# A change to a kernel

A Trainium2 kernel in raw Bass. Each change is traced through the code before it is run; then its result is given, and at the end why.

## The inputs

From the reference program:

~~~python
kernel_name = 'mk_adj_preln_d4_adj_r2_8f47ef'
~~~

The reference program's inputs, by name, type and shape:

~~~text
x: float32 [16, 512, 128]
adj: float32 [512, 512]
L0_gnn_W1: float32 [256, 128]
L0_gnn_b1: float32 [256]
L0_gnn_g1: float32 [256]
L0_gnn_be1: float32 [256]
L0_gnn_W2: float32 [128, 256]
L0_gnn_b2: float32 [128]
L0_gnn_g2: float32 [128]
L0_gnn_be2: float32 [128]
L1_gnn_Wg0: float32 [128, 128]
L1_gnn_bg0: float32 [128]
L1_gnn_Wg1: float32 [128, 128]
L1_gnn_bg1: float32 [128]
L1_gnn_Wih: float32 [4, 512, 128]
L1_gnn_Whh: float32 [4, 512, 128]
L1_gnn_bih: float32 [4, 512]
L1_gnn_bhh: float32 [4, 512]
L2_gnn_alpha_train: float32 [512]
L2_gnn_w: float32 [128, 128]
L2_gnn_d: float32 [128]
L2_gnn_fc_in_w: float32 [128, 128]
L2_gnn_fc_in_b: float32 [128]
L3_gnn_W1: float32 [128, 256]
L3_gnn_W2: float32 [256, 512]
L3_gnn_W3: float32 [512, 128]
~~~

## The kernel

This version passes the check below. Parts that the changes do not touch are left out, as marked.

~~~python
import numpy as np
STAGES = 9
def graph_stack_kernel(nc, d):
    import concourse.bass as bass
    from concourse import mybir
    from concourse.alu_op_type import AluOpType as ALU
    from contextlib import ExitStack, contextmanager
    from math import comb
    ACT = mybir.ActivationFunctionType
    AX = mybir.AxisListType
    f32, f32r = mybir.dt.float32, mybir.dt.float32r
    B, N, D = d["x"].shape
    P = 128
    NT = N // P
    C1 = d["L0_gnn_W1"].shape[0] // P
# ... lines 16 to 20 left out
    STEPS = 8
    DT = 1.0 / STEPS
    PAIRS = B // 2
    QUADS = B // 4
# ... lines 25 to 32 left out
    def as_f32(ap):
        return ap.bitcast(f32)
    def products(out, w, m, first, last):
        nc.tensor.matmul(out, w[0], m[0], start=first, stop=False)
        nc.tensor.matmul(out, w[0], m[1], start=False, stop=False)
        return nc.tensor.matmul(out, w[1], m[0], start=False, stop=last)
    with ExitStack() as top:
        def sb(ctx, name, shape, dt=f32):
            return ctx.enter_context(nc.sbuf_tensor(name, shape, dt))
# ... lines 42 to 45 left out
        def sem(ctx, name):
            in_stage.append(nc.alloc_semaphore(name=name, num=windows[0][len(in_stage)]))
            return in_stage[-1]
# ... lines 49 to 55 left out
        bank = [top.enter_context(nc.psum_tensor(f"bank{i}", [P, 512], f32)) for i in range(8)]
# ... lines 57 to 80 left out
        def wait_apart(eng, semaphore, value):
            eng.wait_ge(semaphore, value)
            for engine, passed in s_passed:
                if engine is eng:
                    eng.sem_inc(passed, 1)
# ... lines 86 to 108 left out
        def ln_rstd(dve, ln, q):
# ... lines 110 to 115 left out
            nc.vector.scalar_tensor_tensor(out=shift[:], in0=mv[:, :, :, 0], scalar=-1.0, in1=rstd[:],
                                           op0=ALU.mult, op1=ALU.mult).then_inc(ln.rstd_ready, 1)
# ... lines 118 to 125 left out
        def ln_split(eng, ln, s, q, used=None, used_at=None):
# ... lines 127 to 131 left out
            eng.tensor_tensor(HN[s][1][:], XN[s][:], as_f32(HN[s][0][:]), ALU.subtract).then_inc(ln.ready[s], 1)
# ... lines 133 to 136 left out
        def ln_first_stats(dve, ln):
            for s in range(2):
                dve.sem_inc(ln.ready[s], 1)
# ... lines 140 to 143 left out
        def ln_taken(eng, ln):
# ... lines 145 to 150 left out
            for semaphore, n in counts:
                eng.sem_inc(semaphore, n)
# ... lines 153 to 179 left out
        W2T = sb2(l0, "W2T", [P, C1, D])
        H1 = sb(l0, "H1", [P, C1, B, N])
# ... lines 182 to 190 left out
        with stage() as c:
# ... lines 192 to 218 left out
            s_hi = sem(c, "weight_hi_ready")
            s_lo = sem(c, "weight_lo_ready")
# ... lines 221 to 239 left out
            def _(sp):
                def load_x(q):
                    return sp.dma_start(X[:, 4 * q:4 * q + 4], d["x"][4 * q:4 * q + 4].rearrange("b (t p) f -> p b t f", p=P))
                sp.dma_start(A, d["adj"].rearrange("(t p) n -> p t n", p=P)).then_inc(s_A, 16)
                load_x(0).then_inc(s_x0, 16)
                srcs = {"bih": d["L1_gnn_bih"], "bhh": d["L1_gnn_bhh"]}
                for name in ("bih", "bhh"):
                    a, n = rows[name]
                    sp.dma_start(vrows[a:a + n, :], srcs[name].rearrange("l (g p) -> (l g) p", p=P)).then_inc(s_vec, 16)
                for name, key in (("b1", "L0_gnn_b1"), ("g1", "L0_gnn_g1"), ("be1", "L0_gnn_be1"), ("b2", "L0_gnn_b2"),
                                  ("g2", "L0_gnn_g2"), ("be2", "L0_gnn_be2"), ("bg1", "L1_gnn_bg1"),
                                  ("alpha", "L2_gnn_alpha_train"), ("d", "L2_gnn_d"), ("fcb", "L2_gnn_fc_in_b")):
                    a, n = rows[name]
                    sp.dma_start(vrows[a:a + n, :], d[key].rearrange("(r p) -> r p", p=P)).then_inc(s_vec, 16)
                sp.dma_start(wih, d["L1_gnn_Wih"].rearrange("l (g p) k -> p l g k", p=P)).then_inc(s_lw, 16)
                sp.dma_start(whh, d["L1_gnn_Whh"].rearrange("l (g p) k -> p l g k", p=P)).then_inc(s_lw, 16)
                for q in range(1, QUADS):
                    load_x(q).then_inc(s_x, 16)
                sp.dma_start(adj[:], d["adj"].rearrange("(t p) n -> p t n", p=P)).then_inc(s_x, 16)
                sp.dma_start(w_n[:], d["L2_gnn_w"]).then_inc(s_x, 16)
                sp.dma_start(fc_n[:], d["L2_gnn_fc_in_w"]).then_inc(s_x, 16)
            @block.scalar
            def _(act):
# ... lines 263 to 282 left out
                for j, (tiles, dst) in enumerate(w_jobs):
                    act.wait_ge(s_tr, j + 1)
                    nc.scalar.activation(dst[0], bank[4 + j % W_BANKS][:, 0:P * len(tiles)], ACT.Copy).then_inc(s_hi, 1)
            @block.gpsimd
            def _(pool):
                nc.gpsimd.memset(ident[:], 0.0).then_inc(s_const, 1)
                nc.gpsimd.memset(ones[:], 1.0).then_inc(s_const, 1)
                nc.gpsimd.memset(eps_col[:], EPS).then_inc(s_const, 1)
                pool.wait_ge(s_const, 3)
                nc.gpsimd.affine_select(out=ident[:], in_=ident[:], compare_op=ALU.not_equal, fill=1.0, base=0,
                                        pattern=[[-1, P]], channel_multiplier=1).then_inc(s_const, 1)
            @block.tensor
            def _(pe):
# ... lines 296 to 318 left out
                for j, (tiles, dst) in enumerate(w_jobs):
                    if j == 3:
                        pe.wait_ge(s_vecs, 1)
                    if j >= W_BANKS:
                        pe.wait_ge(s_lo, j - W_BANKS + 1)
# ... lines 324 to 327 left out
            def _(dve):
# ... lines 329 to 331 left out
                nc.vector.tensor_reduce(rowsum[:], A, AX.X, ALU.add).then_inc(s_sum, 1)
# ... lines 333 to 336 left out
                nc.vector.tensor_reduce(diag[:], diag_blocks[:], AX.X, ALU.add).then_inc(s_sum, 1)
                for u in range(NT):
                    dve.wait_ge(s_AThi, u + 1)
                    nc.vector.tensor_reduce(colsum[:, u:u + 1], bank[u][:], AX.X, ALU.add).then_inc(s_sum, 1)
                dve.wait_ge(s_sum, 3 + NT)
                nc.vector.scalar_tensor_tensor(out=deg[:], in0=rowsum[:], scalar=1.0, in1=colsum[:],
                                               op0=ALU.add, op1=ALU.add).then_inc(s_sum, 1)
                dve.wait_ge(s_sum, 4 + NT)
                nc.vector.tensor_tensor(deg[:], deg[:], diag[:], ALU.subtract).then_inc(s_deg, 1)
                for u in range(NT):
                    dve.wait_ge(s_AThi, u + 1)
                    nc.vector.tensor_tensor(AT[1][:, u], bank[u][:], as_f32(AT[0][:, u]), ALU.subtract).then_inc(s_ATlo, 1)
# ... lines 349 to 357 left out
                for t in range(NT):
                    nc.vector.tensor_scalar(A[:, t], A[:, t], dinv[:, t:t + 1], None, ALU.mult).then_inc(s_scaled, 1)
# ... lines 360 to 364 left out
                nc.vector.tensor_tensor(lstm_bias[:], vec[:, a:a + 4 * SKIPS], vec[:, b:b + 4 * SKIPS], ALU.add).then_inc(s_vecs, 1)
# ... lines 366 to 369 left out
                nc.vector.tensor_scalar(bias_g1[:], bank[5][:], col("bg1"), None, ALU.mult).then_inc(s_bc, 1)
# ... lines 371 to 377 left out
                for j, (tiles, dst) in enumerate(w_jobs):
                    dve.wait_ge(s_hi, j + 1)
                    nc.vector.tensor_tensor(dst[1], bank[4 + j % W_BANKS][:, 0:P * len(tiles)], as_f32(dst[0]),
                                            ALU.subtract).then_inc(s_lo, 1)
                ln_first_split(dve, ln)
                dve.wait_ge(s_x, 16 * (QUADS + 2))
        if STAGES >= 1:
            with stage() as c:
# ... lines 386 to 396 left out
                def _(pe):
                    def agg(q, s):
                        pe.wait_ge(ln.ready[s], q + 2)
                        aggregate(bank[s][:], HN[s], AhT).then_inc(s_agg, 1)
                    def pair(q, first, left):
                        for s in range(2):
                            b = 2 * q + s
                            pe.wait_ge(s_alo, b + 1)
                            for h in range(C1):
                                pe.wait_ge(s_h1, C1 * b + h + 1)
                                products(bank[2 + 2 * s + h][:], (W1T[0][:, h * P:(h + 1) * P], W1T[1][:, h * P:(h + 1) * P]),
                                         (AG[s][0][:], AG[s][1][:]), True, True).then_inc(s_w1, 1)
                            if left:
                                agg(q + 1, s)
                    agg(0, 0)
                    agg(0, 1)
                    all_pairs(pe, pair)
                @block.scalar
                def _(act):
# ... lines 416 to 418 left out
                    def h1(q, s):
                        b = 2 * q + s
                        for h in range(C1):
                            wait_apart(act, s_w1, C1 * b + h + 1)
                            out = H1[:, h, bass.ds(b, 1)].rearrange("p a n -> p (a n)")
# ... lines 424 to 437 left out
                    act.sem_inc(s_h1, FREE)
# ... lines 439 to 447 left out
                def _(pool):
                    ln_split_all(pool, ln, s_agg)
                @block.vector
                def _(dve):
                    def agg_lo(q, s):
                        dve.wait_ge(s_ahi, 2 * q + s + 1)
                        nc.vector.tensor_tensor(AG[s][1][:], bank[s][:], as_f32(AG[s][0][:]), ALU.subtract).then_inc(s_alo, 1)
                    def h1_stats(q, s):
                        b = 2 * q + s
                        for h in range(C1):
                            dve.wait_ge(s_h1, FREE + C1 * b + h + 1)
                            nc.vector.bn_stats(st1[:, h, bass.ds(b, 1)].rearrange("p a k -> p (a k)"),
                                               H1[:, h, bass.ds(b, 1)].rearrange("p a n -> p (a n)"))
# ... lines 461 to 471 left out
                    ln_taken(dve, ln)
                    ln_stats(dve, ln, 1)
                    ln_rstd(dve, ln, 1)
                    agg_lo(0, 0)
                    ln_stats(dve, ln, 2)
                    agg_lo(0, 1)
# ... lines 478 to 488 stand in the diff
                s_sc = sem(c, "bn1_scale_ready")
                s_y = sem(c, "bn1_applied")
                s_hi = sem(c, "bn1_hi_ready")
                s_lo = sem(c, "bn1_lo_ready")
                s_lo1 = sem(c, "bn1_lo_second_ready")
                s_w2 = sem(c, "w2_done")
                s_o = sem(c, "out2_ready")
                block = c.enter_context(nc.Block())
                @block.scalar
                def _(act):
# ... lines 499 to 525 stand in the diff
                        last = nc.vector.bn_aggr(bn[:, h], st1[:, h].rearrange("p b k -> p (b k)"))
                    last.then_inc(s_mv, 1)
                    dve.wait_ge(s_std, 1)
                    nc.vector.reciprocal(bn_rstd[:, 0:C1], bn_std[:, 0:C1]).then_inc(s_sc, 1)
                    dve.wait_ge(s_sc, 1)
                    g, be = rows["g1"][0], rows["be1"][0]
                    nc.vector.tensor_tensor(bn_scale[:, 0:C1], bn_rstd[:, 0:C1], vec[:, g:g + C1], ALU.mult).then_inc(s_sc, 1)
                    dve.wait_ge(s_sc, 2)
# ... lines 534 to 577 stand in the diff
                Y2 = [sb(c, f"Y2_{s}", [P, N]) for s in range(4)]
                s_mv = sem(c, "bn2_mv_ready")
                s_std = sem(c, "bn2_std_ready")
                s_sc = sem(c, "bn2_scale_ready")
                s_y = sem(c, "bn2_applied")
                s_t = sem(c, "bn2_transposed")
# ... lines 584 to 587 left out
                def _(act):
                    act.wait_ge(s_mv, 1)
                    nc.scalar.activation(bn_std[:, C1:C1 + 1], bn[:, C1, 1:2], ACT.Sqrt, bias=eps_col[:]).then_inc(s_std, 1)
                    act.wait_ge(s_sc, 4)
                    def normed(i):
                        for s in range(4):
                            b = 4 * i + s
                            wait_apart(act, s_t, b + 1)
                            nc.scalar.activation(Y2[s][:], H1[:, 0, bass.ds(b, 1)].rearrange("p a n -> p (a n)"), ACT.Identity,
                                                 bias=bn_shift[:, C1:C1 + 1], scale=bn_scale[:, C1:C1 + 1]).then_inc(s_y, 1)
                    with act.Fori(0, QUADS - 1) as i:
                        normed(i)
                    ln_std(act, ln, 0)
                    normed(QUADS - 1)
                    ln_apply(act, ln, 0, 0)
                    ln_apply(act, ln, 1, 0)
                @block.tensor
                def _(pe):
                    pe.sem_inc(s_t, 4)
                    with pe.Fori(0, QUADS) as i:
                        for s in range(4):
                            b = 4 * i + s
                            pe.wait_ge(s_y, b + 1)
                            pe.wait_ge(s_x, b + 1)
                            for t in range(NT):
                                last = nc.tensor.transpose(bank[s][:, t * P:(t + 1) * P], Y2[s][:, t * P:(t + 1) * P], ident[:])
                            last.then_inc(s_t, 1)
                @block.vector
                def _(dve):
                    dve.sem_inc(s_x, 4)
# ... lines 618 to 621 left out
                    nc.vector.tensor_tensor(bn_scale[:, C1:C1 + 1], bn_rstd[:, C1:C1 + 1], col("g2"), ALU.mult).then_inc(s_sc, 1)
                    dve.wait_ge(s_sc, 2)
                    nc.vector.tensor_tensor(bn_shift[:, C1:C1 + 1], bn[:, C1, 0:1], bn_scale[:, C1:C1 + 1], ALU.mult).then_inc(s_sc, 1)
                    dve.wait_ge(s_sc, 3)
                    nc.vector.tensor_tensor(bn_shift[:, C1:C1 + 1], col("be2"), bn_shift[:, C1:C1 + 1], ALU.subtract).then_inc(s_sc, 1)
                    def add(i):
                        for s in range(4):
                            b = 4 * i + s
                            dve.wait_ge(s_t, 4 + b + 1)
                            xb = X[:, bass.ds(b, 1)].rearrange("p a t f -> p (a t f)")
                            nc.vector.tensor_tensor(xb, bank[s][:], xb, ALU.add).then_inc(s_x, 1)
                    add(0)
                    dve.wait_ge(s_x, 4 + 2)
                    ln_first_stats(dve, ln)
                    add(1)
                    ln_rstd(dve, ln, 0)
                    with dve.Fori(0, QUADS - 2) as i:
                        add(i + 2)
                    ln_first_split(dve, ln)
        l0.close()
        if STAGES >= 2:
            H = sb2(l1, "H", [P, B, N])
            with stage() as c:
                AG = [sb2(c, f"AG1_{s}", [P, N]) for s in range(2)]
# ... lines 646 to 665 left out
                def _(pe):
# ... lines 667 to 678 left out
                    def wg1(q, s):
                        pe.wait_ge(s_a2lo, 2 * q + s + 1)
                        pe.wait_ge(s_t2, 2 * q + s + 1)
                        products(bank[6 + s][:], (Wg1[0][:], Wg1[1][:]), (AG2[s][0][:], AG2[s][1][:]), True, True).then_inc(s_g1, 1)
# ... lines 683 to 699 left out
                def _(act):
# ... lines 701 to 703 left out
                    def h1_hi(q, s):
                        act.wait_ge(s_t1, 2 * q + s + 1)
                        nc.scalar.activation(G1[s][0][:], T1[s][:], ACT.Relu).then_inc(s_h1hi, 1)
# ... lines 707 to 709 left out
                    def H_hi(q, s):
                        b = 2 * q + s
                        wait_apart(act, s_t2, 2 + b + 1)
                        nc.scalar.activation(H[0][:, bass.ds(b, 1)].rearrange("p a n -> p (a n)"), T2[s][:], ACT.Relu).then_inc(s_Hhi, 1)
# ... lines 714 to 743 left out
                def _(pool):
                    ln_split_all(pool, ln, s_a1)
                @block.vector
                def _(dve):
                    def agg1_lo(q, s):
                        dve.wait_ge(s_a1hi, 2 * q + s + 1)
                        nc.vector.tensor_tensor(AG[s][1][:], bank[s][:], as_f32(AG[s][0][:]), ALU.subtract).then_inc(s_a1lo, 1)
                    def t1(q, s):
                        dve.wait_ge(s_g0, 2 * q + s + 1)
                        nc.vector.tensor_tensor(T1[s][:].rearrange("p t f -> p (t f)"), bank[2 + s][:],
                                                bias_g0[:].rearrange("p t f -> p (t f)"), ALU.add).then_inc(s_t1, 1)
# ... lines 755 to 758 left out
                    def agg2_lo(q, s):
                        dve.wait_ge(s_a2hi, 2 * q + s + 1)
                        nc.vector.tensor_tensor(AG2[s][1][:], bank[4 + s][:], as_f32(AG2[s][0][:]), ALU.subtract).then_inc(s_a2lo, 1)
                    def t2(q, s):
                        dve.wait_ge(s_g1, 2 * q + s + 1)
                        nc.vector.tensor_tensor(T2[s][:], bank[6 + s][:], bias_g1[:], ALU.add).then_inc(s_t2, 1)
# ... lines 765 to 792 left out
                    dve.sem_inc(s_t2, 2)
# ... lines 794 to 842 left out
        if STAGES >= 3:
            with stage() as c:
# ... lines 845 to 884 left out
                def _(act):
# ... lines 886 to 901 left out
                    for s in range(2):
                        act.sem_inc(s_gate[s], 4)
# ... lines 904 to 906 left out
                def _(dve):
                    def new_cell(w, i, t, s):
                        done = 4 + w.gates(i, t)
                        c_, i_, f_, g_ = (v[:, 0:w.CC] for v in (cell[s], gate[s][I_], gate[s][F_], gate[s][G_]))
                        if t == 0:
                            dve.wait_ge(s_gate[s], done + 2)
                            nc.vector.tensor_tensor(c_, i_, g_, ALU.mult).then_inc(s_cell[s], 1)
                        else:
# ... lines 915 to 917 left out
                            nc.vector.tensor_tensor(inp[s][:, 0:w.CC], i_, g_, ALU.mult).then_inc(s_dve[s], 1)
                            dve.wait_ge(s_dve[s], w.sums0 + (w.p - 1) * i + t)
                            nc.vector.tensor_tensor(c_, c_, inp[s][:, 0:w.CC], ALU.add).then_inc(s_cell[s], 1)
                    def new_h(w, i, t, s):
                        dve.wait_ge(s_th[s], w.done(i, t) + 1)
                        nc.vector.tensor_tensor(hf[s][:, 0:w.CC], gate[s][O_][:, 0:w.CC], th[s][:, 0:w.CC], ALU.mult).then_inc(s_hf[s], 1)
                    def split_h(w, i, t, s):
                        hi, lo = (w.columns(H[part], i, t, s) if t == w.p - 1 else w.view(hs[s][part]) for part in range(2))
                        dve.wait_ge(s_hf[s], 2 * w.done(i, t) + 3)
                        nc.vector.tensor_copy(hi, w.view(hf[s])).then_inc(s_hf[s], 1)
                        dve.wait_ge(s_hf[s], 2 * w.done(i, t) + 4)
                        nc.vector.tensor_tensor(lo, w.view(hf[s]), as_f32(hi), ALU.subtract).then_inc(s_h[s], 1)
                    def turn(w, i):
                        for n, (t, s) in enumerate(w.steps):
                            step_before = prior(w, i, n)
                            place = 1 if w.p == 1 else 0 if t == 0 and s == 0 else 2
# ... lines 934 to 943 left out
                    for s in range(2):
                        dve.sem_inc(s_h[s], 1)
                        dve.sem_inc(s_hf[s], 2)
# ... lines 947 to 949 left out
        if STAGES >= 2:
            with stage() as c:
                SLOTS = 8
                BY_VECTOR = (0, 2, 5)
                Y = [sb(c, f"Yl1_{s}", [P, N]) for s in range(SLOTS)]
# ... lines 955 to 958 left out
                def join(eng, g, s):
                    b = SLOTS * g + s
                    eng.wait_ge(s_t, b + 1)
                    eng.tensor_tensor(Y[s][:], as_f32(H[0][:, bass.ds(b, 1)]).rearrange("p a n -> p (a n)"),
                                      as_f32(H[1][:, bass.ds(b, 1)]).rearrange("p a n -> p (a n)"), ALU.add).then_inc(s_y[s], 1)
                @block.gpsimd
                def _(pool):
                    with pool.Fori(0, B // SLOTS) as g:
                        for s in range(SLOTS):
                            if s not in BY_VECTOR:
                                join(nc.gpsimd, g, s)
                @block.tensor
                def _(pe):
                    pe.sem_inc(s_t, SLOTS)
                    with pe.Fori(0, B // SLOTS) as g:
                        for s in range(SLOTS):
                            b = SLOTS * g + s
                            pe.wait_ge(s_y[s], g + 1)
                            pe.wait_ge(s_x, b + 1)
                            for t in range(NT):
                                last = nc.tensor.transpose(bank[s][:, t * P:(t + 1) * P], Y[s][:, t * P:(t + 1) * P], ident[:])
                            last.then_inc(s_t, 1)
                @block.vector
                def _(dve):
                    def add(g, s):
                        b = SLOTS * g + s
                        dve.wait_ge(s_t, SLOTS + b + 1)
                        xb = X[:, bass.ds(b, 1)].rearrange("p a t f -> p (a t f)")
                        nc.vector.tensor_tensor(xb, bank[s][:], xb, ALU.add).then_inc(s_x, 1)
                    def batches(g, more):
                        for s in range(SLOTS):
                            add(g, s)
                            if s == 1:
                                join(nc.vector, g, 5)
                            if s == 3 and more:
                                join(nc.vector, g + 1, 0)
                            if s == 5 and more:
                                join(nc.vector, g + 1, 2)
                    dve.sem_inc(s_x, SLOTS)
                    join(nc.vector, 0, 0)
                    join(nc.vector, 0, 2)
                    with dve.Fori(0, B // SLOTS - 1) as g:
                        batches(g, True)
                    batches(B // SLOTS - 1, False)
        l1.close()
        KB = 3
        KI = (STEPS + KB) // KB
        assert KB * KI == STEPS + 1
        if STAGES >= 4:
            l2 = top.enter_context(ExitStack())
            PT = sb2(l2, "PT", [P, NT, N])
            P2T = sb2(l2, "P2T", [P, NT, N])
            P3T = sb2(l2, "P3T", [P, NT, N])
            Ms = sb2(l2, "Ms", [P, KB, KI, D])
            bias_w = sb(l2, "bias_w", [P, NT, KI, D])
            with stage() as c:
                Pn = sb(c, "Pn", [P, NT, N])
                Pns = sb2(c, "Pns", [P, NT, N])
                alpha_half = sb(c, "alpha_half", [P, NT])
                diag_col = sb(c, "diag_col", [P, NT])
                d_col = sb(c, "d_col", [P, 1])
                wT = sb(c, "wT", [P, D])
                wTd = sb(c, "wTd", [P, D])
                fcb_all = sb(c, "fcb_all", [P, P])
# ... lines 1023 to 1028 stand in the diff
                p2pair = sb(c, "p2pair", [P, NT, 2])
                s_sig = sem(c, "l2_alpha_ready")
                s_v = sem(c, "l2_columns_ready")
                s_Pn = sem(c, "P_rows_ready")
                s_wt = sem(c, "l2_w_transposed")
                s_wts = sem(c, "l2_w_columns_ready")
# ... lines 1035 to 1040 stand in the diff
                s_PTlo = sem(c, "PT_lo_ready")
                s_Pnhi = sem(c, "Pn_hi_ready")
                s_Pnlo = sem(c, "Pn_lo_ready")
                s_pow = sem(c, "P_power_tile_done")
                s_powhi = sem(c, "P_power_hi_ready")
                s_powlo = sem(c, "P_power_lo_ready")
                s_p1 = sem(c, "p1_ready")
                s_p2 = sem(c, "p2_done")
                s_mhi = sem(c, "M_hi_ready")
                s_b = sem(c, "bias_parts_ready")
                ln = LN(c, "first_l2")
                block = c.enter_context(nc.Block())
                def place(j):
# ... lines 1054 to 1059 stand in the diff
                    nc.scalar.activation(alpha_half[:], vec[:, a:a + NT], ACT.Sigmoid).then_inc(s_sig, 1)
                    act.wait_ge(s_Pn, NT + 1)
                    for t in range(NT):
                        nc.scalar.activation(Pns[0][:, t], Pn[:, t], ACT.Copy).then_inc(s_Pnhi, 1)
                    for u in range(NT):
                        act.wait_ge(s_PT, u + 1)
                        nc.scalar.activation(PT[0][:, u], bank[u][:], ACT.Copy).then_inc(s_PThi, 1)
                    ln_std(act, ln, 0)
                    for n in range(2 * NT):
                        act.wait_ge(s_pow, n + 1)
                        m, u = power(n)
                        nc.scalar.activation(m[0][:, u], bank[u][:], ACT.Copy).then_inc(s_powhi, 1)
                        if 1 <= n <= 2:
                            ln_apply(act, ln, n - 1, 0)
                    act.wait_ge(s_m, STEPS + 1)
                    nc.scalar.activation(Ms[0][:], M[:], ACT.Copy).then_inc(s_mhi, 1)
                @block.tensor
                def _(pe):
# ... lines 1078 to 1085 left out
                    for i in range(STEPS + 1):
                        pe.wait_ge(s_q, i + 1)
# ... lines 1088 to 1090 left out
                        nc.tensor.matmul(fr[:, 0:D], fc_n[:], Q[:, i], start=True, stop=True)
                        nc.tensor.matmul(fr[:, D:2 * D], fcb_all[:], Q[:, i], start=True, stop=True).then_inc(s_F, 1)
                        if 1 <= i < STEPS:
                            nc.tensor.matmul(bank[4][:, 0:D], Q[:, i], Q[:, 1], start=True, stop=True).then_inc(s_weff, 1)
                        if i >= 1:
# ... lines 1096 to 1110 left out
                            for k in range(NT):
                                last = products(bank[u][:], (Pns[0][:, k, u * P:(u + 1) * P], Pns[1][:, k, u * P:(u + 1) * P]),
# ... lines 1113 to 1115 left out
                def _(dve):
                    nc.vector.tensor_scalar(fcb_all[:], ones[:], col("fcb"), None, ALU.mult)
                    nc.vector.tensor_copy(Q[:, 0], ident[:]).then_inc(s_q, 1)
                    nc.vector.tensor_scalar(d_col[:], col("d"), 0.0, 1.0, ALU.max, ALU.min).then_inc(s_v, 1)
                    dve.wait_ge(s_sig, 1)
                    nc.vector.tensor_scalar(alpha_half[:], alpha_half[:], 0.5 * DT, None, ALU.mult).then_inc(s_v, 1)
                    dve.wait_ge(s_v, 2)
                    nc.vector.tensor_scalar(diag_col[:], alpha_half[:], -1.0, 1.0 - DT, ALU.mult, ALU.add).then_inc(s_v, 1)
                    dve.wait_ge(s_wt, 1)
                    nc.vector.tensor_copy(wT[:], bank[4][:, 0:D]).then_inc(s_wts, 1)
                    nc.vector.tensor_scalar(wTd[:], bank[4][:, 0:D], d_col[:], None, ALU.mult).then_inc(s_wts, 1)
                    for t in range(NT):
                        nc.vector.tensor_scalar(Pn[:, t], adj[:, t], alpha_half[:, t:t + 1], None, ALU.mult).then_inc(s_Pn, 1)
                    dve.wait_ge(s_Pn, NT)
                    dve.wait_ge(s_v, 3)
                    for t in range(NT):
                        blk = Pn[:, t, t * P:(t + 1) * P]
                        last = nc.vector.scalar_tensor_tensor(out=blk, in0=ident[:], scalar=diag_col[:, t:t + 1], in1=blk,
                                                              op0=ALU.mult, op1=ALU.add)
                    last.then_inc(s_Pn, 1)
                    dve.wait_ge(s_weff, 1)
                    nc.vector.tensor_scalar(Q[:, 1], bank[4][:, 0:D], DT, None, ALU.mult).then_inc(s_q, 1)
                    for t in range(NT):
                        dve.wait_ge(s_Pnhi, t + 1)
                        nc.vector.tensor_tensor(Pns[1][:, t], Pn[:, t], as_f32(Pns[0][:, t]), ALU.subtract).then_inc(s_Pnlo, 1)
                    for u in range(NT):
                        dve.wait_ge(s_PThi, u + 1)
                        nc.vector.tensor_tensor(PT[1][:, u], bank[u][:], as_f32(PT[0][:, u]), ALU.subtract).then_inc(s_PTlo, 1)
                    for i in range(STEPS + 1):
                        if 1 <= i < STEPS:
                            dve.wait_ge(s_weff, i + 1)
                            nc.vector.tensor_copy(Q[:, i + 1], bank[4][:, 0:D]).then_inc(s_q, 1)
                        dve.wait_ge(s_q, i + 1)
# ... lines 1149 to 1161 stand in the diff
                        if i == 0:
                            nc.vector.tensor_copy(M[:, k, o], fr[:, 0:D])
                        else:
                            nc.vector.scalar_tensor_tensor(out=M[:, k, o], in0=fr[:, 0:D], scalar=float(comb(STEPS, j)), in1=M[:, k, o],
                                                           op0=ALU.mult, op1=ALU.add)
                        nc.vector.tensor_scalar(R[:, k, o], fr[:, D:2 * D], float(comb(STEPS, j)), None, ALU.mult).then_inc(s_m, 1)
                        if i >= 1:
# ... lines 1169 to 1171 left out
                            nc.vector.tensor_tensor(m[1][:, u], bank[u][:], as_f32(m[0][:, u]), ALU.subtract).then_inc(s_powlo, 1)
# ... lines 1173 to 1178 left out
                        if i == STEPS - 2:
# ... lines 1180 to 1182 left out
                            nc.vector.tensor_tensor(p2[:], p2pair[:, :, 0], p2pair[:, :, 1], ALU.add).then_inc(s_b, 1)
                            dve.wait_ge(s_m, i + 1)
                            dve.wait_ge(s_b, 2)
                            for t in range(NT):
                                last = nc.vector.tensor_scalar(bias_w[:, t], R[:, 2], p2[:, t:t + 1], None, ALU.mult)
                            last.then_inc(s_b, 1)
                        if i == STEPS - 1:
                            dve.wait_ge(s_m, i + 1)
                            dve.wait_ge(s_b, 3)
                            for t in range(NT):
                                last = nc.vector.scalar_tensor_tensor(out=bias_w[:, t], in0=R[:, 1], scalar=p1[:, t:t + 1], in1=bias_w[:, t],
                                                                      op0=ALU.mult, op1=ALU.add)
                            last.then_inc(s_b, 1)
                        if i == 2:
                            dve.wait_ge(s_Pn, NT + 1)
                            nc.vector.tensor_reduce(p1[:], Pn[:], AX.X, ALU.add).then_inc(s_p1, 1)
# ... lines 1199 to 1201 left out
                            nc.vector.tensor_tensor(p1s[:, :, 1], p1[:], as_f32(p1s[:, :, 0]), ALU.subtract).then_inc(s_p1, 1)
                    dve.wait_ge(s_m, STEPS + 1)
                    dve.wait_ge(s_b, 4)
                    for t in range(NT):
                        nc.vector.tensor_tensor(bias_w[:, t], bias_w[:, t], R[:, 0], ALU.add)
                    dve.wait_ge(s_mhi, 1)
                    nc.vector.tensor_tensor(Ms[1][:], M[:], as_f32(Ms[0][:]), ALU.subtract)
            with stage() as c:
                Y = [[sb2(c, f"Y{k}_{s}", [P, N]) for k in range(KB)] for s in range(2)]
                WF = sb(c, "WF", [P, KI, 4, NT, D])
# ... lines 1212 to 1230 left out
                def _(pe):
# ... lines 1232 to 1238 left out
                    def w(q, s, begins=None):
                        b = 2 * q + s
                        pe.wait_ge(s_ylo, KB * b + KB)
# ... lines 1242 to 1284 left out
                def _(act):
                    def y_hi(q, s):
                        for k in range(KB):
                            act.wait_ge(s_y, KB * (2 * q + s) + k + 1)
# ... lines 1289 to 1291 left out
                    def z_hi(q, s, h):
                        act.wait_ge(s_we, 2 + NT * (2 * q + s) + NT)
                        nc.scalar.activation(Z[0][:, 2 * h + s], WF[:, KI - 1, 2 * h + s], ACT.Copy).then_inc(s_zhi, 1)
# ... lines 1295 to 1326 left out
                def _(pool):
                    def residual(g, j):
                        pool.wait_ge(s_we, 2 + NT * (4 * g + j) + NT)
                        nc.gpsimd.tensor_tensor(WF[:, 0, j].rearrange("p t f -> p (t f)"), WF[:, 0, j].rearrange("p t f -> p (t f)"),
                                                X[:, bass.ds(4 * g + j, 1)].rearrange("p a t f -> p (a t f)"), ALU.add).then_inc(s_wx, 1)
                    def quad(g, more):
                        for h in range(2):
                            q = 2 * g + h
                            ln_split(pool, ln, 1, q + 1, s_y, KB * (2 * q + 2))
                            if h == 0 or more:
                                ln_split(pool, ln, 0, q + 2, s_y, KB * (2 * q + 3))
                            residual(g, 2 * h)
                            residual(g, 2 * h + 1)
                    ln_taken(pool, ln)
                    ln_split(pool, ln, 0, 1, s_y, KB)
                    with pool.Fori(0, QUADS - 1) as g:
                        quad(g, True)
                    quad(QUADS - 1, False)
                @block.vector
                def _(dve):
                    def y_lo(q, s):
                        for k in range(KB):
                            dve.wait_ge(s_yhi, KB * (2 * q + s) + k + 1)
                            nc.vector.tensor_tensor(Y[s][k][1][:], bank[3 * s + k][:], as_f32(Y[s][k][0][:]), ALU.subtract).then_inc(s_ylo, 1)
                    def w_out(q, s, h):
                        j = 2 * h + s
                        for t in range(NT):
                            dve.wait_ge(s_w, NT * (2 * q + s) + t + 1)
                            nc.vector.tensor_tensor(WF[:, :, j, t], bank[6 + t % 2][:, 0:KI * D].rearrange("p (i f) -> p i f", i=KI),
                                                    bias_w[:, t], ALU.add).then_inc(s_we, 1)
                    def z_lo(g, j):
                        dve.wait_ge(s_zhi, 4 * g + j + 1)
                        nc.vector.tensor_tensor(Z[1][:, j], WF[:, KI - 1, j], as_f32(Z[0][:, j]), ALU.subtract).then_inc(s_z, 1)
                    def quad(g, more):
# ... lines 1361 to 1377 left out
                        for t in range(NT):
                            dve.wait_ge(s_r1, NT * g + t + 1)
                            nc.vector.tensor_tensor(WF[:, 1, :, t], bank[6 + t % 2][:].rearrange("p (b f) -> p b f", b=4), WF[:, 1, :, t],
                                                    ALU.add).then_inc(s_t1, 1)
                            dve.wait_ge(s_z1hi, NT * g + t + 1)
                            nc.vector.tensor_tensor(Z1[1][:, :, t], WF[:, 1, :, t], as_f32(Z1[0][:, :, t]), ALU.subtract).then_inc(s_z1, 1)
# ... lines 1384 to 1386 left out
                        for t in range(NT):
                            dve.wait_ge(s_r2, NT * g + t + 1)
                            nc.vector.tensor_tensor(X[:, bass.ds(4 * g, 4), t], bank[6 + t % 2][:].rearrange("p (b f) -> p b f", b=4),
                                                    WF[:, 0, :, t], ALU.add).then_inc(s_xo, 1)
                    dve.sem_inc(s_we, 2)
                    dve.sem_inc(s_xo, 2)
# ... lines 1393 to 1401 left out
        if STAGES >= 5:
# ... lines 1403 to 1406 left out
            with stage() as c:
# ... lines 1408 to 1415 left out
                s_hi = sem(c, "l3_matrix_hi_ready")
                block = c.enter_context(nc.Block())
                @block.sync
                def _(sp):
                    sp.dma_start(w1f[:], d["L3_gnn_W1"]).then_inc(s_w, 16)
                    sp.dma_start(w2f[:], d["L3_gnn_W2"].rearrange("(t p) n -> p t n", p=P)).then_inc(s_w, 16)
                    sp.dma_start(w3f[:], d["L3_gnn_W3"].rearrange("(t p) n -> p t n", p=P)).then_inc(s_w, 16)
                @block.tensor
                def _(pe):
                    pe.wait_ge(s_sq, NT)
                    for u in range(NT):
                        for t in range(NT):
                            last = nc.tensor.transpose(bank[u][:, t * P:(t + 1) * P], A3[:, t, u * P:(u + 1) * P], ident[:])
                        last.then_inc(s_T, 1)
                @block.gpsimd
                def _(pool):
                    for t in range(NT - 1, NT):
                        nc.gpsimd.tensor_tensor(A3[:, t], adj[:, t], adj[:, t], ALU.mult).then_inc(s_sq, 1)
                @block.scalar
                def _(act):
                    for u in range(NT):
                        act.wait_ge(s_T, u + 1)
                        nc.scalar.activation(WqT[0][:, u], bank[u][:], ACT.Copy).then_inc(s_hi, 1)
                    act.wait_ge(s_w, 48)
                    nc.scalar.activation(W1s[0][:], w1f[:], ACT.Copy).then_inc(s_whi, 1)
                    nc.scalar.activation(W2s[0][:], w2f[:], ACT.Copy).then_inc(s_whi, 1)
                    nc.scalar.activation(W3s[0][:], w3f[:], ACT.Copy).then_inc(s_whi, 1)
                @block.vector
                def _(dve):
                    for t in range(NT - 1):
                        nc.vector.tensor_tensor(A3[:, t], adj[:, t], adj[:, t], ALU.mult).then_inc(s_sq, 1)
                    for u in range(NT):
                        dve.wait_ge(s_hi, u + 1)
                        nc.vector.tensor_tensor(WqT[1][:, u], bank[u][:], as_f32(WqT[0][:, u]), ALU.subtract)
                    dve.wait_ge(s_whi, 3)
                    nc.vector.tensor_tensor(W1s[1][:], w1f[:], as_f32(W1s[0][:]), ALU.subtract)
                    nc.vector.tensor_tensor(W2s[1][:], w2f[:], as_f32(W2s[0][:]), ALU.subtract)
                    nc.vector.tensor_tensor(W3s[1][:], w3f[:], as_f32(W3s[0][:]), ALU.subtract)
            with stage() as c:
# ... lines 1455 to 1569 left out
                def _(act):
# ... lines 1571 to 1575 left out
                    def h1_hi(q, s):
                        for n in range(HB):
                            act.wait_ge(s_h1, HB * (2 * q + s) + n + 1)
                            nc.scalar.activation(GH[s][0][:, 2 * n:2 * n + 2], bank[4 * s + 1 + n][:].rearrange("p (t f) -> p t f", t=2),
                                                 ACT.Relu).then_inc(s_h1hi, 1)
# ... lines 1581 to 1584 left out
                    def h2_hi(q, s):
                        for o in range(H3B):
                            act.wait_ge(s_h2, H3B * (2 * q + s) + o + 1)
                            nc.scalar.activation(H2[s][0][:, o], bank[4 * s + H2BANK[o]][:], ACT.Relu).then_inc(s_h2hi, 1)
# ... lines 1589 to 1633 left out
                def _(pool):
                    ln_split_all(pool, ln, s_u1)
                @block.vector
                def _(dve):
                    def u1_lo(q, s):
                        dve.wait_ge(s_u1hi, 2 * q + s + 1)
                        nc.vector.tensor_tensor(U1[s][1][:], bank[4 * s][:], as_f32(U1[s][0][:]), ALU.subtract).then_inc(s_u1lo, 1)
                    def h1_lo(q, s):
                        for n in range(HB):
                            dve.wait_ge(s_h1hi, HB * (2 * q + s) + n + 1)
                            nc.vector.scalar_tensor_tensor(out=GH[s][1][:, 2 * n:2 * n + 2], in0=bank[4 * s + 1 + n][:].rearrange("p (t f) -> p t f", t=2),
                                                           scalar=0.0, in1=as_f32(GH[s][0][:, 2 * n:2 * n + 2]), op0=ALU.max, op1=ALU.subtract).then_inc(s_h1lo, 1)
                    def u2_lo(q, s):
                        for f in range(H3A):
                            dve.wait_ge(s_u2hi, H3A * (2 * q + s) + f + 1)
                            nc.vector.tensor_tensor(U2[s][1][:, f], bank[4 * s + U2BANK[f]][:], as_f32(U2[s][0][:, f]), ALU.subtract).then_inc(s_u2lo, 1)
                    def h2_lo(q, s):
                        for o in range(H3B):
                            dve.wait_ge(s_h2hi, H3B * (2 * q + s) + o + 1)
                            nc.vector.scalar_tensor_tensor(out=H2[s][1][:, o], in0=bank[4 * s + H2BANK[o]][:], scalar=0.0,
                                                           in1=as_f32(H2[s][0][:, o]), op0=ALU.max, op1=ALU.subtract).then_inc(s_h2lo, 1)
# ... lines 1655 to 1700 left out
                def _(sp):
                    with sp.Fori(0, QUADS) as g:
                        for t in range(NT):
                            sp.wait_ge(s_fo, 1 + NT * g + t + 1)
                            sp.dma_start(d["out"][bass.ds(4 * g, 4), t * P:(t + 1) * P, :].rearrange("b p f -> p b f"),
                                         X[:, bass.ds(4 * g, 4), t]).then_inc(s_out, 16)
                    sp.wait_ge(s_out, 16 * NT * QUADS)
# ... lines 1708 to 1712 left out
                def _(sp):
                    for q in range(4):
                        sp.dma_start(d["out"][4 * q:4 * q + 4].rearrange("b (t p) f -> p b t f", p=P), X[:, 4 * q:4 * q + 4]).then_inc(s_out, 16)
                    sp.wait_ge(s_out, 64)
# ... lines 1717 to 1730 left out
~~~

## The check

Each version is built for the chip and then run in the instruction-level simulator with its race detector on. The run must end, and the outputs must be finite and agree with the reference within bounds. A version can fail by a data race, a semaphore race, a deadlock, NaN or inf, wrong values, a read of memory that it has not written, or a refusal by the build. The simulator fills memory that was never written with NaN and refuses most reads of bytes that still belong to an earlier tile.

## Change 1, to the kernel above

~~~diff
--- before.py
+++ after.py
@@ -478,11 +478,11 @@
                     all_pairs(dve, pair)
             l0a.close()
             with stage() as c:
-                Y1 = [sb(c, f"Y1_{s}", [P, C1, N]) for s in range(2)]
+                Y1 = [sb(c, f"Y1_{s}", [P, C1, N]) for s in range(4)]
                 Y1s = [sb2(c, f"Y1s_{s}", [P, C1, N]) for s in range(2)]
                 DVE_COLS = C1 * N // 2
                 def low_part(eng, s, cols):
-                    y, hi, lo = (v.rearrange("p c n -> p (c n)") for v in (Y1[s][:], as_f32(Y1s[s][0][:]), Y1s[s][1][:]))
+                    y, hi, lo = (v.rearrange("p c n -> p (c n)") for v in (Y1[s][:], as_f32(Y1s[s % 2][0][:]), Y1s[s % 2][1][:]))
                     return eng.tensor_tensor(lo[:, cols], y[:, cols], hi[:, cols], ALU.subtract)
                 s_mv = sem(c, "bn1_mv_ready")
                 s_std = sem(c, "bn1_std_ready")
@@ -499,27 +499,32 @@
                     act.wait_ge(s_mv, 1)
                     nc.scalar.activation(bn_std[:, 0:C1], bn[:, 0:C1, 1], ACT.Sqrt, bias=eps_col[:]).then_inc(s_std, 1)
                     act.wait_ge(s_sc, 4)
-                    def bn1(q, s, ahead=True):
+                    def bn1(g, s, ahead=True):
+                        b = 4 * g + s
                         if ahead:
-                            act.wait_ge(s_lo, 2 * (q - 1) + s + 1)
-                            wait_apart(act, s_lo1, 2 * (q - 1) + s + 1)
+                            act.wait_ge(s_lo, b - 3)
+                            wait_apart(act, s_lo1, b - 3)
                         for h in range(C1):
-                            nc.scalar.activation(Y1[s][:, h], H1[:, h, bass.ds(2 * q + s, 1)].rearrange("p a n -> p (a n)"), ACT.Relu,
+                            nc.scalar.activation(Y1[s][:, h], H1[:, h, bass.ds(b, 1)].rearrange("p a n -> p (a n)"), ACT.Relu,
                                                  bias=bn_shift[:, h:h + 1], scale=bn_scale[:, h:h + 1]).then_inc(s_y, 1)
-                    def out2(q, s):
-                        b = 2 * q + s
+                    def out2(g, s):
+                        b = 4 * g + s
                         wait_apart(act, s_w2, b + 1)
                         nc.scalar.activation(H1[:, 0, bass.ds(b, 1)].rearrange("p a n -> p (a n)"), bank[s][:], ACT.Identity,
                                              bias=col("b2")).then_inc(s_o, 1)
-                    act.sem_inc(s_o, 2)
+                    act.sem_inc(s_o, 4)
                     bn1(0, 0, ahead=False)
                     bn1(0, 1, ahead=False)
-                    with act.Fori(0, PAIRS - 1) as q:
-                        for s in range(2):
-                            bn1(q + 1, s)
-                            out2(q, s)
-                    out2(PAIRS - 1, 0)
-                    out2(PAIRS - 1, 1)
+                    bn1(0, 2, ahead=False)
+                    out2(0, 0)
+                    bn1(0, 3, ahead=False)
+                    out2(0, 1)
+                    with act.Fori(0, QUADS - 1) as g:
+                        for s in range(4):
+                            bn1(g + 1, s)
+                            out2(g + s // 2, (s + 2) % 4)
+                    out2(QUADS - 1, 2)
+                    out2(QUADS - 1, 3)
                 @block.vector
                 def _(dve):
                     for h in range(C1):
@@ -534,44 +539,47 @@
                     nc.vector.tensor_tensor(bn_shift[:, 0:C1], bn[:, 0:C1, 0], bn_scale[:, 0:C1], ALU.mult).then_inc(s_sc, 1)
                     dve.wait_ge(s_sc, 3)
                     nc.vector.tensor_tensor(bn_shift[:, 0:C1], vec[:, be:be + C1], bn_shift[:, 0:C1], ALU.subtract).then_inc(s_sc, 1)
-                    def split(q, s, ahead=True):
-                        b = 2 * q + s
+                    def split(g, s, ahead=True):
+                        b = 4 * g + s
                         dve.wait_ge(s_y, C1 * b + C1)
                         if ahead:
                             dve.wait_ge(s_w2, b - 1)
-                        nc.vector.tensor_copy(Y1s[s][0][:], Y1[s][:]).then_inc(s_hi, 1)
+                        nc.vector.tensor_copy(Y1s[s % 2][0][:], Y1[s][:]).then_inc(s_hi, 1)
                         dve.wait_ge(s_hi, b + 1)
                         low_part(nc.vector, s, slice(0, DVE_COLS)).then_inc(s_lo, 1)
-                    def out2_stats(q, s):
-                        b = 2 * q + s
-                        dve.wait_ge(s_o, 2 + b + 1)
+                    def out2_stats(g, s):
+                        b = 4 * g + s
+                        dve.wait_ge(s_o, 4 + b + 1)
                         nc.vector.bn_stats(st2[:, bass.ds(b, 1)].rearrange("p a k -> p (a k)"),
                                            H1[:, 0, bass.ds(b, 1)].rearrange("p a n -> p (a n)"))
                     split(0, 0, ahead=False)
                     split(0, 1, ahead=False)
-                    with dve.Fori(0, PAIRS - 1) as q:
-                        for s in range(2):
-                            split(q + 1, s)
-                            out2_stats(q, s)
-                    out2_stats(PAIRS - 1, 0)
-                    out2_stats(PAIRS - 1, 1)
+                    split(0, 2)
+                    out2_stats(0, 0)
+                    split(0, 3)
+                    out2_stats(0, 1)
+                    with dve.Fori(0, QUADS - 1) as g:
+                        for s in range(4):
+                            split(g + 1, s)
+                            out2_stats(g + s // 2, (s + 2) % 4)
+                    out2_stats(QUADS - 1, 2)
+                    out2_stats(QUADS - 1, 3)
                 @block.gpsimd
                 def _(pool):
-                    with pool.Fori(0, PAIRS) as i:
-                        for s in range(2):
-                            b = 2 * i + s
-                            pool.wait_ge(s_hi, b + 1)
+                    with pool.Fori(0, QUADS) as g:
+                        for s in range(4):
+                            pool.wait_ge(s_hi, 4 * g + s + 1)
                             low_part(nc.gpsimd, s, slice(DVE_COLS, C1 * N)).then_inc(s_lo1, 1)
                 @block.tensor
                 def _(pe):
-                    with pe.Fori(0, PAIRS) as i:
-                        for s in range(2):
-                            b = 2 * i + s
+                    with pe.Fori(0, QUADS) as g:
+                        for s in range(4):
+                            b = 4 * g + s
                             pe.wait_ge(s_lo, b + 1)
                             pe.wait_ge(s_lo1, b + 1)
                             pe.wait_ge(s_o, b + 1)
                             for h in range(C1):
-                                last = products(bank[s][:], (W2T[0][:, h], W2T[1][:, h]), (Y1s[s][0][:, h], Y1s[s][1][:, h]),
+                                last = products(bank[s][:], (W2T[0][:, h], W2T[1][:, h]), (Y1s[s % 2][0][:, h], Y1s[s % 2][1][:, h]),
                                                 h == 0, h == C1 - 1)
                             last.then_inc(s_w2, 1)
             with stage() as c:
@@ -1023,6 +1031,7 @@
                 Q = sb(c, "Q", [P, STEPS + 1, D])
                 M = sb(c, "M", [P, KB, KI, D])
                 R = sb(c, "R", [P, KB, KI, D])
+                Qt = sb(c, "Qt", [P, KB, KI, D])
                 p1 = sb(c, "p1", [P, NT])
                 p1s = sb(c, "p1s", [P, NT, 2], f32r)
                 p2 = sb(c, "p2", [P, NT])
@@ -1035,6 +1044,8 @@
                 s_weff = sem(c, "Q_product_done")
                 s_q = sem(c, "Q_power_ready")
                 s_F = sem(c, "F_and_r_done")
+                s_mp = sem(c, "M_sums_ready")
+                s_qt = sem(c, "Q_multiples_ready")
                 s_m = sem(c, "M_terms_added")
                 s_PT = sem(c, "P_transposed")
                 s_PThi = sem(c, "PT_hi_ready")
@@ -1054,6 +1065,22 @@
                     return j % KB, j // KB
                 def power(n):
                     return (P2T, n) if n < NT else (P3T, n - NT)
+                @block.gpsimd
+                def _(pool):
+                    for i in range(STEPS):
+                        pool.wait_ge(s_q, i + 1)
+                        if i >= 1:
+                            pool.wait_ge(s_mp, i)
+                        for j in range(STEPS - i):
+                            k, o = place(j)
+                            last = nc.gpsimd.tensor_scalar((M if i == 0 else Qt)[:, k, o], Q[:, i], DT * comb(i + j, j), None, ALU.mult)
+                        if i >= 1:
+                            last.then_inc(s_qt, 1)
+                            pool.wait_ge(s_qt, i)
+                            for o in range((STEPS - i + KB - 1) // KB):
+                                n = min(KB, STEPS - i - KB * o)
+                                last = nc.gpsimd.tensor_tensor(M[:, 0:n, o], M[:, 0:n, o], Qt[:, 0:n, o], ALU.add)
+                        last.then_inc(s_mp, 1)
                 @block.scalar
                 def _(act):
                     a = rows["alpha"][0]
@@ -1149,13 +1176,8 @@
                         if i >= 1:
                             dve.wait_ge(s_m, i)
                         dve.wait_ge(s_F, i + 1)
-                        for j in range(STEPS - i):
-                            k, o = place(j)
-                            if i == 0:
-                                nc.vector.tensor_scalar(M[:, k, o], Q[:, 0], DT, None, ALU.mult)
-                            else:
-                                nc.vector.scalar_tensor_tensor(out=M[:, k, o], in0=Q[:, i], scalar=DT * comb(i + j, j), in1=M[:, k, o],
-                                                               op0=ALU.mult, op1=ALU.add)
+                        if i >= 1:
+                            dve.wait_ge(s_mp, i)
                         j = STEPS - i
                         k, o = place(j)
                         fr = bank[5 + i % 2]
~~~

### Trace

1. Hunks in the diff's order.
   - Y1 goes from 2 to 4 slots of [P, C1, N]; Y1s stays at 2, indexed `s % 2`.
   - ACT: `bn1` and `out2` use b = 4g+s, waits are `b - 3`, the credit on s_o is 4, and banks 0..3 are read.
   - DVE: `split` and `out2_stats` use b = 4g+s, with a new prologue and an offset of 4 on s_o.
   - Pool and PE loop over QUADS by four, and PE writes banks 0..3.
   - A new buffer Qt [P, KB, KI, D] and new semaphores s_mp and s_qt.
   - A new Pool block in the first L2 stage computes M's sums into M through Qt.
   - DVE loses its loop over j and gains `dve.wait_ge(s_mp, i)`.

2. Sizes. The banks are [P, 512] and take NT transposes, so N = 512 and NT = 4. Banks `2 + 2*s + h` and the L0 layout fit C1 = 2. The short output path moves 16 batches, so B = 16, QUADS = 4 and PAIRS = 8 are used for the hand run; the formulas hold for any multiple of four.

3. Do the ACT loops cover each batch once? The prologue issues bn1 of 0, 1, 2, then out2(0), bn1(3), out2(1). In the loop at g=0, s=0: bn1(4), out2 at (0,2) = batch 2. s=1: bn1(5), out2(3). s=2: bn1(6), `g + s // 2` = 1, slot 0 = batch 4. s=3: bn1(7), out2(5). The last trip g=2 gives bn1 12..15 and out2 of 10, 11, 12, 13. The tail gives 14 and 15. Both run over 0..15, with out2 two behind. The same index pattern in DVE gives split 0..15 and stats 0..15.

4. Can bn1 overwrite Y1[s] too early? bn1(4) writes Y1[0] after `act.wait_ge(s_lo, b - 3)` = 1 and s_lo1 >= 1. DVE's low part of batch 0 is the first s_lo increment, and it comes after `dve.wait_ge(s_hi, b + 1)`, so the copy's read is covered too. Pool's low part of batch 0 is the first s_lo1 increment. For b=15 the value 12 stands for batches 0..11, and 11 is the last user of slot 3. Batches 0..3 use fresh slots. Closed.

5. Can Y1s, still two deep, be overwritten? split(2) writes Y1s[0][0] after s_w2 >= 1, so PE has finished batch 0. PE had waited for s_lo >= 1 and s_lo1 >= 1, which covers the DVE and Pool reads of the high part. Pool's write to Y1s[0][1] for batch 2 waits for s_hi >= 3, which follows that DVE wait. In the prologue `split(0, 2)` keeps ahead=True, the needed choice; 0 and 1 meet empty slots. At b=15, s_w2 >= 14 stands for batch 13. Closed.

6. Banks. PE batch 4 writes bank 0 at s_o >= 5: credit 4 plus out2(0). Batches 0..3 need 1..4 and pass on the credit. Batch 15 needs 16 = 4 + 12, so out2(11) has left bank 3. ACT reads bank[s] after s_w2 >= b+1. No engine touches a bank while PE writes it: PE on batch b+1 uses another bank. The Trainium skill's PSUM page asks for separation by bank × quadrant, and this gives it. Each output of N = 512 fp32 fills one bank; `h == 0` starts the group and nothing else is open in that bank.

7. Stats: `dve.wait_ge(s_o, 4 + b + 1)` matches the credit: batch 0 at 5, batch 15 at 20 = 4 + 16. H1[:, 0, b] is overwritten by out2(b) only after PE b, which follows split b, which followed bn1(b)'s reads by `C1 * b + C1`. Closed.

8. Is there a cycle? ACT's bn1(b) needs the low parts of b-4, and out2(b-2) needs PE b-2. PE b-2 needs split b-2 and out2(b-6). DVE reaches split b after stats b-3, which needs out2(b-3), issued by ACT before bn1(b). At the start: bn1 0..2 are free, PE 0 runs, out2(0) runs, bn1(3) runs, split 2 needs s_w2 >= 1, stats 0 needs s_o = 5, split 3 needs s_w2 >= 2. Each target lies earlier. No cycle. `wait_apart` also increments a semaphore of s_passed. The call count falls from 30 to 28; nothing printed waits on that total.

9. Space in this stage: Y1 adds 8 KiB, making 16 + 16 KiB for Y1 and Y1s. The L1 stage holds H at 64 KiB, equal to H1, with AG, G1, AG2, T1 and T2. Their printed shapes are not complete, so a total cannot be formed. Nothing printed puts it near the limit.

10. Pool's M sums. i=0: after s_q >= 1, eight `tensor_scalar` write M[j] = DT·comb(j, j)·Q[0], j = 0..7, the removed values. The last raises s_mp to 1. i=1: waits s_q >= 2 and s_mp >= 1, writes Qt[j], j = 0..6, raises s_qt to 1, waits for it, then adds with o = 0, 1, 2 and n = 3, 3, 1, so j = 0..6. i=4: j = 0..3, o = 0, 1 with n = 3, 1; s_qt = 4, s_mp = 5. i=7: j = 0, n = 1; s_mp = 8. The factor `DT * comb(i + j, j)` is unchanged.

11. Does one increment on the last of several Pool instructions cover the others? The Trainium skill's GPSIMD page says that each core begins instruction N+1 only when it has finished its share of N, and completion needs all eight cores. So the last one's completion implies the rest. The page's warning about a core reading another core's partitions does not arise: every operand keeps its partitions, and a wait stands before each read of M or Qt anyway. Reuse of Qt at i follows s_mp >= i, after the previous adds.

12. DVE against Pool on M. DVE at i touches only M[8-i], while Pool at iteration i or later touches j < 8-i. Pool's last write to M[8-i] is in iteration i-1, and `dve.wait_ge(s_mp, i)` waits for it: i=1 reads M[7] at s_mp >= 1; i=8 reads M[0] at s_mp >= 8. M[8] at i=0 is written by DVE alone. Could strided slices such as M[:, 0:3, 0] clash by extent with M[:, 0, 2] (j=6, i=2)? The bytes differ. The kernel already has Pool add into WF[:, 0, j] while DVE may write WF[:, :, j', t], interleaved likewise.

13. Q reads: Q[i] is complete at s_q >= i+1, as only DVE raises s_q in index order, and no printed line rewrites Q. DVE issues Q[i+1] before waiting on s_mp >= i, and Pool's i-1 needs only s_q >= i. No cycle. Removing the DVE products removes no wait: s_q, s_m and s_F remain. ACT reads M after s_m = 9, the last of which follows DVE's s_mp >= 8, so Pool's writes are ordered before `Ms[0]` and `Ms[1]`.

14. Legality: all Pool operands are SBUF f32, scalars are immediates, slices are [P, n, D]. Qt adds 9·128·4 = 4608 bytes. The stage takes two more numbers from `windows[0]`, whose length is left out. Rounding: multiply then add in fp32.

15. Weighing: no printed line yields a fault. The riskiest new access is DVE's read-modify-write of M[8-i] beside Pool's adds, closed by `dve.wait_ge(s_mp, i)` and the shrinking `range(STEPS - i)`. Remaining doubt lies in unseen space and the semaphore window. The forecast is a pass.

Verdict before the run: it passes the check (chance of passing: 88 in 100).

### Result

The version passed the check.

## Why change 1 passed

A near version failed with a data race:

~~~text
RaceCondition: Single-core race (core 0)
READ(Qt) without proper synchronization with prior op WRITE(Qt) which is Pool instruction #101, but this READ is only synchronized with Pool instructions through #100.
Prior Instruction I-5563 :  PL TensorScalarPtr wait:S[M_sums_ready]>=1 out=[dt.float32@Qt_set:[[1024, 128], [1, 128]]] in=[dt.float32@Q_set+128:[[1152, 128], [1, 128]], 0.125] op0=AluOpType.mult reverse0=False op1=AluOpType.bypass reverse1=False apply_transpose=False is_tensor_scalar_addr=False is_scalar_tensor_tensor=False is_tensor_tensor_scan=False negate_second_output=False 
[cut]
~~~

From that version to this one:

~~~diff
--- before.py
+++ after.py
@@ -1032,5 +1032,5 @@
                 M = sb(c, "M", [P, KB, KI, D])
                 R = sb(c, "R", [P, KB, KI, D])
-                Qt = sb(c, "Qt", [P, STEPS, D])
+                Qt = sb(c, "Qt", [P, KB, KI, D])
                 p1 = sb(c, "p1", [P, NT])
                 p1s = sb(c, "p1s", [P, NT, 2], f32r)
@@ -1046,4 +1046,5 @@
                 s_F = sem(c, "F_and_r_done")
                 s_mp = sem(c, "M_sums_ready")
+                s_qt = sem(c, "Q_multiples_ready")
                 s_m = sem(c, "M_terms_added")
                 s_PT = sem(c, "P_transposed")
@@ -1073,9 +1074,11 @@
                         for j in range(STEPS - i):
                             k, o = place(j)
-                            if i == 0:
-                                last = nc.gpsimd.tensor_scalar(M[:, k, o], Q[:, 0], DT, None, ALU.mult)
-                            else:
-                                nc.gpsimd.tensor_scalar(Qt[:, j], Q[:, i], DT * comb(i + j, j), None, ALU.mult)
-                                last = nc.gpsimd.tensor_tensor(M[:, k, o], M[:, k, o], Qt[:, j], ALU.add)
+                            last = nc.gpsimd.tensor_scalar((M if i == 0 else Qt)[:, k, o], Q[:, i], DT * comb(i + j, j), None, ALU.mult)
+                        if i >= 1:
+                            last.then_inc(s_qt, 1)
+                            pool.wait_ge(s_qt, i)
+                            for o in range((STEPS - i + KB - 1) // KB):
+                                n = min(KB, STEPS - i - KB * o)
+                                last = nc.gpsimd.tensor_tensor(M[:, 0:n, o], M[:, 0:n, o], Qt[:, 0:n, o], ALU.add)
                         last.then_inc(s_mp, 1)
                 @block.scalar
~~~

The easiest place to break was Pool's new product-then-add pair on Qt. Here all products of iteration i are issued first. The last one carries `last.then_inc(s_qt, 1)`, and `pool.wait_ge(s_qt, i)` stands before the first add that reads `Qt[:, 0:n, o]`. Pool's M sums from the iteration before are covered by `pool.wait_ge(s_mp, i)`.

The near version had the wait on s_mp, as its message shows, but neither of the two s_qt lines. Its inner loop issued `tensor_scalar(Qt[:, j], ...)` and at once `tensor_tensor(M[:, k, o], M[:, k, o], Qt[:, j], ALU.add)`. The message's prior write, I-5563, waits for `M_sums_ready` >= 1 and multiplies by 0.125, which is DT * comb(1, 0): i = 1, j = 0. The reader is not printed; it is likely the add directly behind it. It was synchronized only through Pool #100, while the write is #101.

The rule comes from the message: program order on Pool does not order a read after the preceding write, so a wait or an explicit drain is needed. The one increment on the last product covers the earlier ones, because a Q7 core finishes its share of one instruction before it starts the next, and completion needs all eight cores (GPSIMD page).

On the Vector side, `dve.wait_ge(s_mp, i)` orders Pool's last write to M[8-i] before the read there.

On a chip. No chip run of this version is shown, and a pass in the simulator leaves that open.

The trace in hindsight. The forecast was right. Steps 10 and 11 decided it: the wait on s_qt stands between the Qt products and the adds, and one increment on the last product covers them all. The recount agrees: for i = 1 there are seven products and adds of 3, 3 and 1; for i = 7 one of each, with s_mp ending at 8; Qt takes 4608 bytes; `wait_apart` calls go from 30 to 28. Steps 9 and 14 rested partly on left-out lines: the space total and the length of `windows[0]`. The pass settles these for the build and the simulator. Step 15 named Vector's access to M as the riskiest; the near version broke on Qt, which steps 10 and 11 had closed.

To carry over. When work moves to Pool and one instruction reads what the Pool instruction just before it wrote, look for a semaphore increment on the writer and a wait before the reader; with products issued as a batch, one increment on the last of them is enough.
